# A change to a kernel

A Trainium2 kernel in raw Bass. Each change is traced through the code before it is run; then its result is given, and at the end why.

## The inputs

From the reference program:

~~~python
kernel_name = 'mk_dlrm_tower_d1_rec_r8_aa4b4a'
~~~

The reference program's inputs, by name, type and shape:

~~~text
dense_ctx: float32 [1024, 16]
ids: int32 [1024, 32]
tbl_0: float32 [12500, 32]
tbl_1: float32 [1000, 32]
tbl_2: float32 [125000, 32]
tbl_3: float32 [1250, 32]
tbl_4: float32 [125000, 32]
tbl_5: float32 [1250, 32]
tbl_6: float32 [1000, 32]
tbl_7: float32 [1250, 32]
tbl_8: float32 [1000, 32]
tbl_9: float32 [125000, 32]
tbl_10: float32 [125000, 32]
tbl_11: float32 [125000, 32]
tbl_12: float32 [1000, 32]
tbl_13: float32 [12500, 32]
tbl_14: float32 [1250, 32]
tbl_15: float32 [12500, 32]
tbl_16: float32 [125000, 32]
tbl_17: float32 [12500, 32]
tbl_18: float32 [12500, 32]
tbl_19: float32 [12500, 32]
tbl_20: float32 [12500, 32]
tbl_21: float32 [1000, 32]
tbl_22: float32 [12500, 32]
tbl_23: float32 [1000, 32]
tbl_24: float32 [12500, 32]
tbl_25: float32 [1250, 32]
tbl_26: float32 [12500, 32]
tbl_27: float32 [1000, 32]
tbl_28: float32 [1250, 32]
tbl_29: float32 [1250, 32]
tbl_30: float32 [1250, 32]
tbl_31: float32 [1250, 32]
W_top1: float32 [272, 512]
b_top1: float32 [512]
W_top2: float32 [512, 256]
b_top2: float32 [256]
W_top3: float32 [256, 1]
L0_rec_filter_0: float32 [1, 1024, 128]
L0_rec_filter_1: float32 [1, 4096, 128]
~~~

## The kernel

This version passes the check below.

~~~python
from contextlib import ExitStack
from typing import NamedTuple
import numpy as np
import concourse.bass as bass
from concourse import mybir
P = 128
F32 = mybir.dt.float32
F32R = mybir.dt.float32r
I32 = mybir.dt.int32
U32 = mybir.dt.uint32
ALU = mybir.AluOpType
ACT = mybir.ActivationFunctionType
AX = mybir.AxisListType.X
FIELDS = 32
DIM = 32
BATCH = 1024
UNITS = 128
DENSE = 16
HID1, HID2 = 512, 256
BTILES = BATCH // P
QD = 4
QUADS = DIM // QD
ITERS = BTILES * QUADS
LAST_SHIFT = FIELDS // 2
SHIFTS = P // FIELDS
CHUNKS = LAST_SHIFT // SHIFTS + 1
LAST_ROWS = FIELDS // 2
ROUNDS = CHUNKS + 2
GROUP = 4
STEPS = QD * FIELDS // GROUP
BANKS = STEPS // 2
TILE_BANKS = BANKS // QD
MACS = BANKS * GROUP
SLOTS = 8
POOL_OPS = 6
MLP_PE, MLP_ACT = 4, 9
class Quad(NamedTuple):
    n: object
    bt: object
    q: object
    prepares: bool
    mixes: bool
    sums: bool
    opens: bool
    closes: bool
def quads(engine):
    yield Quad(0, 0, 0, True, False, False, True, False)
    yield Quad(1, 0, 1, True, True, False, False, False)
    with engine.Fori(2, QUADS) as q:
        yield Quad(q, 0, q, True, True, True, False, False)
    with engine.Fori(1, BTILES) as bt:
        yield Quad(bt * QUADS, bt, 0, True, True, True, True, False)
        yield Quad(bt * QUADS + 1, bt, 1, True, True, True, False, True)
        with engine.Fori(2, QUADS) as q:
            yield Quad(bt * QUADS + q, bt, q, True, True, True, False, False)
    yield Quad(ITERS, BTILES, 0, False, True, True, True, False)
    yield Quad(ITERS + 1, BTILES, 1, False, False, True, False, True)
def wait(engine, semaphore, count):
    if isinstance(count, int) and count <= 0:
        return
    engine.wait_ge(semaphore, count)
def selection_matrices():
    s, m = np.divmod(np.arange(P), FIELDS)
    takes = [m] + [m + SHIFTS * t + s for t in range(CHUNKS)]
    ones = np.arange(FIELDS)[:, None, None] == np.stack(takes)[None] % FIELDS
    return np.ascontiguousarray(np.concatenate([ones, ones]).astype(np.float32))
def build_program(nc, dense, ids, tables, w1t, b1t, w2t, b2t, w3t, filter0, filter1, selection, out):
    ctx = ExitStack()
    with ctx:
        def sb(name, shape, dt=F32):
            return ctx.enter_context(nc.sbuf_tensor(name, shape, dt))
        def ps(name):
            return ctx.enter_context(nc.psum_tensor(name, [P, 512], F32))
        def sem(name):
            return ctx.enter_context(nc.semaphore(name))
        ids_sb = sb("ids_sb", [P, BTILES, FIELDS], I32)
        idx_now = sb("idx_now", [P, FIELDS], I32)
        e_land = sb("e_land", [P, FIELDS, DIM])
        e_cur = sb("e_cur", [P, DIM, FIELDS])
        e_quad = sb("e_quad", [P, QD, SHIFTS, FIELDS])
        parts = sb("parts", [2 * FIELDS, 512], F32R)
        select_raw = sb("select_raw", [2 * FIELDS, CHUNKS + 1, P])
        select = sb("select", [2 * FIELDS, CHUNKS + 1, P], F32R)
        x0 = sb("x0", [P, QD, FIELDS])
        ident = sb("ident", [P, P])
        fold_a = sb("fold_a", [P, CHUNKS, UNITS])
        fold_b = sb("fold_b", [P, CHUNKS, UNITS])
        w0 = sb("w0", [P, CHUNKS, UNITS])
        base_t = sb("base_t", [P, 512])
        pairs = sb("pairs", [P, 2, 512])
        cur1 = sb("cur1", [P, 512])
        cur1_hi = sb("cur1_hi", [P, 512], F32R)
        cur1_lo = sb("cur1_lo", [P, 512], F32R)
        w1_raw = sb("w1_raw", [P, FIELDS * UNITS])
        w1_hi = sb("w1_hi", [P, FIELDS * UNITS], F32R)
        w1_lo = sb("w1_lo", [P, FIELDS * UNITS], F32R)
        mac = sb("mac", [P, 2, 2, UNITS])
        prod = sb("prod", [P, SLOTS, GROUP * UNITS])
        sum_a = sb("sum_a", [P, GROUP * UNITS])
        sum_b = sb("sum_b", [P, GROUP * UNITS])
        sum_c = sb("sum_c", [P, 2 * UNITS])
        sum_d = sb("sum_d", [P, 2 * UNITS])
        cur2 = sb("cur2", [P, QD, UNITS])
        acc1 = sb("acc1", [P, QD, P])
        acc2 = sb("acc2", [P, QD, UNITS])
        sum1 = sb("sum1", [P, P])
        sum2 = sb("sum2", [P, UNITS])
        dense_sb = sb("dense_sb", [P, BTILES, DENSE])
        dense_now = sb("dense_now", [P, DENSE])
        in2_t = sb("in2_t", [P, P])
        in3_t = sb("in3_t", [DENSE, P])
        top1 = sb("top1", [P, 2, HID1])
        top1_d = sb("top1_d", [DENSE, HID1])
        top2 = sb("top2", [P, HID1 // P, HID2])
        top3 = sb("top3", [P, HID2 // P])
        bias1 = sb("bias1", [P, HID1 // P])
        bias2 = sb("bias2", [P, HID2 // P])
        h1_t = sb("h1_t", [P, HID1 // P, P])
        h2_t = sb("h2_t", [P, HID2 // P, P])
        y_sb = sb("y_sb", [1, BATCH])
        mix = [ps(f"mix{i}") for i in range(4)]
        trans = [ps(f"trans{i}") for i in range(2)]
        cur1_ps = ps("cur1_ps")
        mlp_ps = ps("mlp_ps")
        ids_loaded = sem("ids_loaded")
        idx_ready = sem("idx_ready")
        gathered = sem("gathered")
        land_copied = sem("land_copied")
        fold_loaded = sem("fold_loaded")
        fold_zeroed = sem("fold_zeroed")
        select_loaded = sem("select_loaded")
        select_ready = sem("select_ready")
        w0_ready = sem("w0_ready")
        w1_loaded = [sem(f"w1_loaded{i}") for i in range(4)]
        w1_hi_ready = sem("w1_hi_ready")
        w1_lo_ready = sem("w1_lo_ready")
        mlp_loaded = sem("mlp_loaded")
        dense_loaded = sem("dense_loaded")
        ident_steps = sem("ident_steps")
        quad_staged = sem("quad_staged")
        x0_staged = sem("x0_staged")
        transposed = sem("transposed")
        parts_high = sem("parts_high")
        parts_ready = sem("parts_ready")
        base_ready = sem("base_ready")
        pairs_ready = sem("pairs_ready")
        layer1_done = sem("layer1_done")
        cur1_ready = sem("cur1_ready")
        hi_ready = sem("hi_ready")
        lo_ready = sem("lo_ready")
        mix_done = sem("mix_done")
        macs_done = sem("macs_done")
        prods_done = sem("prods_done")
        pool_done = sem("pool_done")
        acc1_added = sem("acc1_added")
        acc1_closed = sem("acc1_closed")
        acc1_zeroed = sem("acc1_zeroed")
        acc2_added = sem("acc2_added")
        acc2_closed = sem("acc2_closed")
        acc2_zeroed = sem("acc2_zeroed")
        dense_ready = sem("dense_ready")
        mlp_pe = sem("mlp_pe")
        mlp_act = sem("mlp_act")
        stored = sem("stored")
        block = ctx.enter_context(nc.Block())
        w1_view = filter1[0].rearrange("(h m) n -> m h n", m=UNITS)
        w0_view = filter0[0]
        W1_PART = FIELDS * UNITS // 4
        def fold_loads():
            for shift in range(LAST_SHIFT + 1):
                t, s = divmod(shift, SHIFTS)
                count = FIELDS if shift < LAST_SHIFT else LAST_ROWS
                for m0, m1, turn in ((0, min(count, FIELDS - shift), 0), (FIELDS - shift, count, FIELDS)):
                    if m0 >= m1:
                        continue
                    a0 = (m0 + shift - turn) * FIELDS + m0
                    b0 = m0 * FIELDS + m0 + shift - turn
                    span = (m1 - m0 - 1) * (FIELDS + 1) + 1
                    rows = slice(FIELDS * s + m0, FIELDS * s + m1)
                    yield fold_a[rows, t, :], w0_view[a0:a0 + span:FIELDS + 1, :]
                    if shift:
                        yield fold_b[rows, t, :], w0_view[b0:b0 + span:FIELDS + 1, :]
        N_FOLD = len(list(fold_loads()))
        @block.sync
        def _(sp):
            sp.dma_start(ids_sb[:], ids.rearrange("(t p) f -> p t f", p=P)).then_inc(ids_loaded, 16)
            sp.dma_start(select_raw[:], selection).then_inc(select_loaded, 16)
            for dst, src in fold_loads():
                sp.dma_start(dst, src).then_inc(fold_loaded, 16)
            sp.dma_start(dense_sb[:], dense.rearrange("(t p) c -> p t c", p=P)).then_inc(dense_loaded, 16)
            sp.dma_start(top1[:], w1t[0:2 * P, :].rearrange("(k p) n -> p k n", p=P)).then_inc(mlp_loaded, 16)
            sp.dma_start(top1_d[:], w1t[2 * P:2 * P + DENSE, :]).then_inc(mlp_loaded, 16)
            sp.dma_start(top2[:], w2t.rearrange("(k p) n -> p k n", p=P)).then_inc(mlp_loaded, 16)
            with nc.allow_non_contiguous_dma(reason="a few hundred words"):
                sp.dma_start(top3[:], w3t.rearrange("(k p) o -> p (k o)", p=P)).then_inc(mlp_loaded, 16)
                sp.dma_start(bias1[:], b1t.rearrange("(k p) -> p k", p=P)).then_inc(mlp_loaded, 16)
                sp.dma_start(bias2[:], b2t.rearrange("(k p) -> p k", p=P)).then_inc(mlp_loaded, 16)
            sp.wait_ge(mlp_act, 1 + MLP_ACT * BTILES)
            sp.dma_start(out.rearrange("b o -> o b"), y_sb[:]).then_inc(stored, 16)
            sp.wait_ge(stored, 16)
        @block.gpsimd
        def _(pool):
            def set_indices(bt):
                nc.gpsimd.tensor_copy(idx_now[:], ids_sb[:, bt, :]).then_inc(idx_ready, 1)
                pool.wait_ge(idx_ready, bt + 1)
            def gather(f):
                nc.gpsimd.indirect_dma_start(
                    out=e_land[:, f, :], out_offset=None, in_=tables[f],
                    in_offset=bass.IndirectOffsetOnAxis(ap=idx_now[:, f:f + 1].bitcast(U32), axis=0),
                ).then_inc(gathered, 16)
            pool.wait_ge(ids_loaded, 16)
            set_indices(0)
            for f in range(FIELDS):
                gather(f)
            nc.gpsimd.memset(ident[:], 0.0).then_inc(ident_steps, 1)
            pool.wait_ge(ident_steps, 1)
            nc.gpsimd.affine_select(out=ident[:], in_=ident[:], compare_op=ALU.not_equal, fill=1.0,
                                    base=0, pattern=[[-1, P]], channel_multiplier=1).then_inc(ident_steps, 1)
            def add_products(quad, j):
                tile = (quad.n - 1) * QD + j
                ops = tile * POOL_OPS
                slot = [(j * TILE_BANKS + i) % SLOTS for i in range(TILE_BANKS)]
                wait(pool, pool_done, ops - POOL_OPS + 3)
                pool.wait_ge(prods_done, tile * 16 + 2 * GROUP)
                nc.gpsimd.tensor_tensor(sum_a[:], prod[:, slot[0], :], prod[:, slot[1], :],
                                        ALU.add).then_inc(pool_done, 1)
                pool.wait_ge(prods_done, tile * 16 + 4 * GROUP)
                nc.gpsimd.tensor_tensor(sum_b[:], prod[:, slot[2], :], prod[:, slot[3], :],
                                        ALU.add).then_inc(pool_done, 1)
                pool.wait_ge(pool_done, ops + 2)
                nc.gpsimd.tensor_tensor(sum_a[:], sum_a[:], sum_b[:], ALU.add).then_inc(pool_done, 1)
                pool.wait_ge(pool_done, ops + 3)
                nc.gpsimd.tensor_tensor(sum_c[:], sum_a[:, 0:2 * UNITS], sum_a[:, 2 * UNITS:],
                                        ALU.add).then_inc(pool_done, 1)
                pool.wait_ge(pool_done, ops + 4)
                pool.wait_ge(macs_done, (tile + 1) * 16)
                nc.gpsimd.tensor_tensor(sum_d[:], sum_c[:], mac[:, j % 2, :, :].rearrange("p a n -> p (a n)"),
                                        ALU.add).then_inc(pool_done, 1)
                pool.wait_ge(pool_done, ops + 5)
                if j == 0:
                    if not isinstance(quad.n, int) or quad.n > 1:
                        pool.wait_ge(acc2_added, quad.n)
                nc.gpsimd.tensor_tensor(cur2[:, j, :], sum_d[:, 0:UNITS], sum_d[:, UNITS:],
                                        ALU.add).then_inc(pool_done, 1)
            def mix_quad(quad, fields):
                for j in range(QD):
                    add_products(quad, j)
                    for f in fields[j::QD]:
                        gather(f)
            def mix_batch_tile(bt, gathers):
                for q in range(QUADS):
                    if gathers and q == 0:
                        pool.wait_ge(land_copied, bt + 1)
                        pool.wait_ge(gathered, 16 * FIELDS * (bt + 1))
                        set_indices(bt + 1)
                    fields = list(range(2 * q * QD, 2 * (q + 1) * QD)) if gathers and q < QUADS // 2 else []
                    mix_quad(Quad(bt * QUADS + q + 1, bt, q, True, True, True, False, False), fields)
            mix_batch_tile(0, True)
            with pool.Fori(1, BTILES - 1) as bt:
                mix_batch_tile(bt, True)
            mix_batch_tile(BTILES - 1, False)
        @block.scalar
        def _(act):
            for i in range(4):
                part = slice(i * W1_PART, (i + 1) * W1_PART)
                act.dma_start(w1_raw[:, part].rearrange("p (h n) -> p h n", n=UNITS),
                              w1_view[:, i * FIELDS // 4:(i + 1) * FIELDS // 4, :]).then_inc(w1_loaded[i], 16)
            act.wait_ge(select_loaded, 16)
            nc.scalar.activation(select[:], select_raw[:], ACT.Copy).then_inc(select_ready, 1)
            for i in range(4):
                part = slice(i * W1_PART, (i + 1) * W1_PART)
                act.wait_ge(w1_loaded[i], 16)
                nc.scalar.activation(w1_hi[:, part], w1_raw[:, part], ACT.Copy).then_inc(w1_hi_ready, 1)
            act.sem_inc(mlp_act, 1)
            act.wait_ge(mlp_loaded, 16 * 6)
            def multiply(quad, a):
                n = quad.n
                bank = (n - 1) * BANKS + a
                j = a // TILE_BANKS
                if a == 0 or a == BANKS // 2:
                    act.wait_ge(x0_staged, 2 * n - 1 if a == 0 else 2 * n)
                act.wait_ge(mix_done, (n - 1) * STEPS + 2 * a + 2)
                wait(act, pool_done, ((n - 1) * QD + j - 2) * POOL_OPS + (1 if a % TILE_BANKS < 2 else 2))
                for i in range(GROUP):
                    h = (a % TILE_BANKS) * 2 * GROUP + GROUP + i
                    nc.scalar.activation(prod[:, a % SLOTS, i * UNITS:(i + 1) * UNITS],
                                         mix[(2 * a + 1) % 4][:, i * UNITS:(i + 1) * UNITS], ACT.Copy,
                                         scale=x0[:, j, h:h + 1]).then_inc(prods_done, 1)
            def split_high(n, half):
                act.wait_ge(cur1_ready, n + 1)
                wait(act, mix_done, (n - 1) * STEPS + (half + 1) * STEPS // 2)
                cols = slice(half * 256, half * 256 + 256)
                nc.scalar.activation(cur1_hi[:, cols], cur1[:, cols], ACT.Copy).then_inc(hi_ready, 1)
            def round_fields(n):
                act.wait_ge(transposed, n * ROUNDS + 1)
                nc.scalar.activation(parts[:], trans[0][0:2 * FIELDS, :], ACT.Copy).then_inc(parts_high, 1)
            def copy_base(n):
                act.wait_ge(transposed, n * ROUNDS + 2)
                wait(act, pairs_ready, n * CHUNKS)
                nc.scalar.activation(base_t[:], trans[1][:], ACT.Copy).then_inc(base_ready, 1)
            def finish_layer1(n):
                act.wait_ge(layer1_done, (n + 1) * CHUNKS)
                wait(act, lo_ready, 2 * n)
                wait(act, acc1_added, n)
                wait(act, hi_ready, 2 * n)
                nc.scalar.activation(cur1[:], cur1_ps[:], ACT.Relu).then_inc(cur1_ready, 1)
                split_high(n, 0)
            def mlp_stage(bt, k):
                u = bt - 1
                act.wait_ge(mlp_pe, 1 + u * MLP_PE + k + 1)
                if k == 0:
                    nc.scalar.activation(in2_t[:], mlp_ps[:, 0:P], ACT.Copy).then_inc(mlp_act, 1)
                    nc.scalar.activation(in3_t[:], mlp_ps[0:DENSE, P:2 * P], ACT.Copy).then_inc(mlp_act, 1)
                elif k == 1:
                    for c in range(HID1 // P):
                        nc.scalar.activation(h1_t[:, c, :], mlp_ps[:, c * P:(c + 1) * P], ACT.Relu,
                                             bias=bias1[:, c:c + 1]).then_inc(mlp_act, 1)
                elif k == 2:
                    for c in range(HID2 // P):
                        nc.scalar.activation(h2_t[:, c, :], mlp_ps[:, c * P:(c + 1) * P], ACT.Relu,
                                             bias=bias2[:, c:c + 1]).then_inc(mlp_act, 1)
                else:
                    nc.scalar.activation(y_sb[0:1, bass.ds(u * P, P)], mlp_ps[0:1, 0:P],
                                         ACT.Copy).then_inc(mlp_act, 1)
            for quad in quads(act):
                n = quad.n
                if not quad.mixes:
                    if quad.prepares:
                        round_fields(n)
                        copy_base(n)
                        finish_layer1(n)
                    else:
                        for k in range(MLP_PE):
                            mlp_stage(quad.bt, k)
                    continue
                for a in range(BANKS):
                    multiply(quad, a)
                    if a == 1:
                        split_high(n - 1, 1)
                    if quad.prepares and a == 2:
                        round_fields(n)
                    if quad.prepares and a == 5:
                        copy_base(n)
                    if quad.prepares and a == 12:
                        finish_layer1(n)
                    if quad.closes and a in (8, 10, 12, 14):
                        mlp_stage(quad.bt, (a - 8) // 2)
        @block.vector
        def _(dve):
            nc.vector.memset(fold_b[0:FIELDS, 0, :], 0.0).then_inc(fold_zeroed, 1)
            nc.vector.memset(acc1[:], 0.0).then_inc(acc1_zeroed, 1)
            nc.vector.memset(acc2[:], 0.0).then_inc(acc2_zeroed, 1)
            dve.sem_inc(acc2_added, 1)
            dve.wait_ge(fold_loaded, 16 * N_FOLD)
            dve.wait_ge(fold_zeroed, 1)
            nc.vector.tensor_tensor(w0[:, 0:4, :], fold_a[:, 0:4, :], fold_b[:, 0:4, :],
                                    ALU.add).then_inc(w0_ready, 1)
            nc.vector.tensor_tensor(w0[0:LAST_ROWS, 4, :], fold_a[0:LAST_ROWS, 4, :], fold_b[0:LAST_ROWS, 4, :],
                                    ALU.add).then_inc(w0_ready, 1)
            for i in range(4):
                part = slice(i * W1_PART, (i + 1) * W1_PART)
                dve.wait_ge(w1_hi_ready, i + 1)
                nc.vector.tensor_tensor(w1_lo[:, part], w1_raw[:, part], w1_hi[:, part].bitcast(F32),
                                        ALU.subtract).then_inc(w1_lo_ready, 1)
            dve.wait_ge(dense_loaded, 16)
            def open_batch_tile(bt):
                dve.wait_ge(gathered, 16 * FIELDS * (bt + 1))
                wait(dve, quad_staged, bt * QUADS)
                nc.vector.tensor_copy(e_cur[:],
                                      e_land[:].rearrange("p f d -> p d f")).then_inc(land_copied, 1)
            def stage_quad(quad):
                n = quad.n
                dve.wait_ge(land_copied, quad.bt + 1)
                wait(dve, transposed, (n - 1) * ROUNDS + 1)
                wait(dve, x0_staged, 2 * n)
                now = e_cur[:, bass.ds(quad.q * QD, QD), :].unsqueeze(2)
                nc.vector.tensor_copy(e_quad[:], now.to_broadcast((P, QD, SHIFTS, FIELDS))).then_inc(quad_staged, 1)
            def split_fields(n):
                dve.wait_ge(parts_high, n + 1)
                low = slice(FIELDS, 2 * FIELDS)
                nc.vector.tensor_tensor(parts[low, :], trans[0][low, :], parts[low, :].bitcast(F32),
                                        ALU.subtract).then_inc(parts_ready, 1)
            def stage_x0(n, half):
                dve.wait_ge(quad_staged, n + 1)
                wait(dve, prods_done, (n - 1) * MACS + (half + 1) * MACS // 2)
                wait(dve, macs_done, (n - 1) * MACS + (half + 1) * MACS // 2)
                nc.vector.tensor_copy(x0[:, 2 * half:2 * half + 2, :],
                                      e_quad[:, 2 * half:2 * half + 2, 0, :]).then_inc(x0_staged, 1)
            def multiply_pairs(n, t):
                rows = P if t < CHUNKS - 1 else LAST_ROWS
                dve.wait_ge(transposed, n * ROUNDS + t + 3)
                if t == 0:
                    dve.wait_ge(base_ready, n + 1)
                wait(dve, layer1_done, n * CHUNKS + max(t - 1, 0))
                nc.vector.tensor_tensor(pairs[0:rows, t % 2, :], trans[t % 2][0:rows, :],
                                        base_t[0:rows, :], ALU.mult).then_inc(pairs_ready, 1)
            def split_low(n, half):
                dve.wait_ge(hi_ready, 2 * n + half + 1)
                wait(dve, mix_done, (n - 1) * STEPS + (half + 1) * STEPS // 2)
                cols = slice(half * 256, half * 256 + 256)
                nc.vector.tensor_tensor(cur1_lo[:, cols], cur1[:, cols], cur1_hi[:, cols].bitcast(F32),
                                        ALU.subtract).then_inc(lo_ready, 1)
            def add_acc1(n, bt):
                dve.wait_ge(cur1_ready, n + 1)
                dve.wait_ge(acc1_zeroed, bt + 1)
                wait(dve, acc1_added, n)
                flat = acc1[:].rearrange("p j b -> p (j b)")
                nc.vector.tensor_tensor(flat, flat, cur1[:], ALU.add).then_inc(acc1_added, 1)
            def close_acc1(bt):
                dve.wait_ge(acc1_added, bt * QUADS)
                dve.wait_ge(mlp_pe, 1 + MLP_PE * (bt - 1))
                nc.vector.tensor_reduce(sum1[:], acc1[:].rearrange("p j b -> p b j"), AX,
                                        ALU.add).then_inc(acc1_closed, 1)
                if not isinstance(bt, int):
                    dve.wait_ge(acc1_closed, bt)
                    nc.vector.memset(acc1[:], 0.0).then_inc(acc1_zeroed, 1)
            def add_acc2(quad):
                n = quad.n
                dve.wait_ge(pool_done, (n - 1) * QD * POOL_OPS)
                dve.wait_ge(acc2_zeroed, quad.bt if quad.opens or quad.closes else quad.bt + 1)
                dve.wait_ge(acc2_added, n - 1)
                nc.vector.scalar_tensor_tensor(acc2[:], cur2[:], 0.0, acc2[:], ALU.max,
                                               ALU.add).then_inc(acc2_added, 1)
            def close_acc2(n, bt):
                dve.wait_ge(acc2_added, n)
                dve.wait_ge(mlp_pe, 1 + MLP_PE * (bt - 1))
                nc.vector.tensor_reduce(sum2[:], acc2[:].rearrange("p j n -> p n j"), AX,
                                        ALU.add).then_inc(acc2_closed, 1)
                nc.vector.tensor_copy(dense_now[:], dense_sb[:, bt - 1, :]).then_inc(dense_ready, 1)
                if not isinstance(bt, int):
                    dve.wait_ge(acc2_closed, bt)
                    nc.vector.memset(acc2[:], 0.0).then_inc(acc2_zeroed, 1)
            def multiply_add(n, e):
                j = e // TILE_BANKS
                if e == 0 or e == BANKS // 2:
                    dve.wait_ge(x0_staged, 2 * n - 1 if e == 0 else 2 * n)
                dve.wait_ge(mix_done, (n - 1) * STEPS + 2 * e + 1)
                if e % TILE_BANKS == 0:
                    wait(dve, pool_done, ((n - 1) * QD + j - 2) * POOL_OPS + 5)
                for i in range(GROUP):
                    k = (e % TILE_BANKS) * GROUP + i
                    h = (e % TILE_BANKS) * 2 * GROUP + i
                    src = mix[(2 * e) % 4][:, i * UNITS:(i + 1) * UNITS]
                    dst = mac[:, j % 2, i % 2, :]
                    scale = x0[:, j, h:h + 1]
                    if k < 2:
                        nc.vector.tensor_scalar(dst, src, scale, None, ALU.mult).then_inc(macs_done, 1)
                    else:
                        dve.wait_ge(macs_done, (n - 1) * MACS + e * GROUP + i - 1)
                        nc.vector.scalar_tensor_tensor(dst, src, scale, dst, ALU.mult,
                                                       ALU.add).then_inc(macs_done, 1)
            for quad in quads(dve):
                n = quad.n
                if not quad.mixes:
                    if quad.prepares:
                        open_batch_tile(0)
                        stage_quad(quad)
                        stage_x0(n, 0)
                        split_fields(n)
                        for t in range(CHUNKS):
                            multiply_pairs(n, t)
                        split_low(n, 0)
                        add_acc1(n, quad.bt)
                    else:
                        add_acc2(quad)
                        close_acc2(n, quad.bt)
                    continue
                for e in range(BANKS):
                    multiply_add(n, e)
                    if e == 0:
                        stage_x0(n - 1, 1)
                        if quad.opens:
                            if quad.prepares:
                                open_batch_tile(quad.bt)
                            close_acc1(quad.bt)
                        if quad.prepares:
                            stage_quad(quad)
                    if e == 2:
                        split_low(n - 1, 1)
                    if quad.sums and e == 5:
                        add_acc2(quad)
                        if quad.closes:
                            close_acc2(n, quad.bt)
                    if quad.prepares:
                        if e == 4:
                            split_fields(n)
                        if e in (6, 7, 8, 9, 10):
                            multiply_pairs(n, e - 6)
                        if e == 12:
                            stage_x0(n, 0)
                        if e == 14:
                            split_low(n, 0)
                        if e == 15:
                            add_acc1(n, quad.bt)
        @block.tensor
        def _(pe):
            def transpose_fields(n):
                pe.wait_ge(quad_staged, n + 1)
                wait(pe, pairs_ready, n * CHUNKS)
                for d in range(QD):
                    op = nc.tensor.transpose(trans[0][:, d * P:(d + 1) * P],
                                             e_quad[:, d, :, :].rearrange("p c f -> p (c f)"), ident[:])
                op.then_inc(transposed, 1)
            def place_fields(n, r):
                if r == 1:
                    pe.wait_ge(parts_ready, n + 1)
                    wait(pe, pairs_ready, n * CHUNKS - 1)
                elif r == 3:
                    pe.wait_ge(base_ready, n + 1)
                elif r > 3:
                    pe.wait_ge(pairs_ready, n * CHUNKS + r - 3)
                nc.tensor.matmul(trans[r % 2][:], select[:, r - 1, :], parts[:],
                                 start=True, stop=True).then_inc(transposed, 1)
            def layer1(n, t):
                rows = LAST_ROWS if t == CHUNKS - 1 else P
                pe.wait_ge(pairs_ready, n * CHUNKS + t + 1)
                if t == 0:
                    wait(pe, cur1_ready, n)
                nc.tensor.matmul(cur1_ps[:], w0[0:rows, t, :], pairs[0:rows, t % 2, :],
                                 start=(t == 0), stop=(t == CHUNKS - 1)).then_inc(layer1_done, 1)
            def layer2(n, s):
                j, k = divmod(s, STEPS // QD)
                if k == 0 and j % 2 == 0:
                    pe.wait_ge(lo_ready, 2 * n - 1 if j == 0 else 2 * n)
                bank = (n - 1) * BANKS + s // 2
                wait(pe, prods_done if s % 2 else macs_done, (bank - 1) * GROUP)
                hi, lo = cur1_hi[:, j * P:(j + 1) * P], cur1_lo[:, j * P:(j + 1) * P]
                cols = slice(k * GROUP * UNITS, (k + 1) * GROUP * UNITS)
                nc.tensor.matmul(mix[s % 4][:], hi, w1_hi[:, cols], start=True, stop=False)
                nc.tensor.matmul(mix[s % 4][:], hi, w1_lo[:, cols], start=False, stop=False)
                nc.tensor.matmul(mix[s % 4][:], lo, w1_hi[:, cols], start=False, stop=True).then_inc(mix_done, 1)
            def mlp_stage(bt, k):
                u = bt - 1
                if k == 0:
                    pe.wait_ge(acc2_closed, bt)
                    pe.wait_ge(dense_ready, bt)
                    pe.wait_ge(mlp_act, 1 + u * MLP_ACT)
                    nc.tensor.transpose(mlp_ps[:, 0:P], sum2[:], ident[:])
                    nc.tensor.transpose(mlp_ps[0:DENSE, P:2 * P], dense_now[:], ident[:]).then_inc(mlp_pe, 1)
                elif k == 1:
                    pe.wait_ge(acc1_closed, bt)
                    pe.wait_ge(mlp_act, 1 + u * MLP_ACT + 2)
                    for c in range(HID1 // P):
                        cols = slice(c * P, (c + 1) * P)
                        nc.tensor.matmul(mlp_ps[:, cols], top1[:, 0, cols], sum1[:], start=True, stop=False)
                        nc.tensor.matmul(mlp_ps[:, cols], top1[:, 1, cols], in2_t[:], start=False, stop=False)
                        op = nc.tensor.matmul(mlp_ps[:, cols], top1_d[:, cols], in3_t[:], start=False, stop=True)
                    op.then_inc(mlp_pe, 1)
                elif k == 2:
                    pe.wait_ge(mlp_act, 1 + u * MLP_ACT + 6)
                    for c in range(HID2 // P):
                        cols = slice(c * P, (c + 1) * P)
                        for i in range(HID1 // P):
                            op = nc.tensor.matmul(mlp_ps[:, cols], top2[:, i, cols], h1_t[:, i, :],
                                                  start=(i == 0), stop=(i == HID1 // P - 1))
                    op.then_inc(mlp_pe, 1)
                else:
                    pe.wait_ge(mlp_act, 1 + u * MLP_ACT + 8)
                    for i in range(HID2 // P):
                        op = nc.tensor.matmul(mlp_ps[0:1, 0:P], top3[:, i:i + 1], h2_t[:, i, :],
                                              start=(i == 0), stop=(i == HID2 // P - 1))
                    op.then_inc(mlp_pe, 1)
            ROUND_AT = {5: 0, 10: 1, 11: 2, 14: 3, 17: 4, 19: 5, 21: 6}
            LAYER1_AT = {18: 0, 20: 1, 22: 2, 24: 3, 26: 4}
            MLP_AT = {17: 0, 20: 1, 24: 2, 28: 3}
            pe.sem_inc(mlp_pe, 1)
            pe.wait_ge(ident_steps, 2)
            for quad in quads(pe):
                n = quad.n
                if not quad.mixes:
                    if quad.prepares:
                        pe.wait_ge(w0_ready, 2)
                        transpose_fields(n)
                        pe.wait_ge(select_ready, 1)
                        for r in range(1, ROUNDS):
                            place_fields(n, r)
                            if r >= 3:
                                layer1(n, r - 3)
                        layer1(n, CHUNKS - 1)
                        pe.wait_ge(w1_lo_ready, 4)
                        pe.wait_ge(mlp_loaded, 16 * 6)
                    else:
                        for k in range(MLP_PE):
                            mlp_stage(quad.bt, k)
                    continue
                for s in range(STEPS):
                    if quad.prepares and s in ROUND_AT:
                        if ROUND_AT[s] == 0:
                            transpose_fields(n)
                        else:
                            place_fields(n, ROUND_AT[s])
                    if quad.prepares and s in LAYER1_AT:
                        layer1(n, LAYER1_AT[s])
                    if quad.closes and s in MLP_AT:
                        mlp_stage(quad.bt, MLP_AT[s])
                    layer2(n, s)
def kernel(**inputs):
    import concourse.bacc as bacc
    from concourse.bass_utils import run_bass_kernel_spmd
    nc = bacc.Bacc("TRN2", target_bir_lowering=False, num_devices=1)
    names = (["dense_ctx", "ids"] + [f"tbl_{f}" for f in range(FIELDS)]
             + ["W_top1", "b_top1", "W_top2", "b_top2", "W_top3", "L0_rec_filter_0", "L0_rec_filter_1"])
    arrays, aps = {}, {}
    for name in names:
        a = np.ascontiguousarray(inputs[name])
        arrays[f"in_{name}"] = a
        aps[name] = nc.dram_tensor(f"in_{name}", a.shape, mybir.dt.from_np(a.dtype), kind="ExternalInput").ap()
    arrays["selection"] = selection_matrices()
    selection = nc.dram_tensor("selection", arrays["selection"].shape, F32, kind="ExternalInput").ap()
    out = nc.dram_tensor("out_y", (BATCH, 1), F32, kind="ExternalOutput").ap()
    build_program(nc, aps["dense_ctx"], aps["ids"], [aps[f"tbl_{f}"] for f in range(FIELDS)],
                  aps["W_top1"], aps["b_top1"], aps["W_top2"], aps["b_top2"], aps["W_top3"],
                  aps["L0_rec_filter_0"], aps["L0_rec_filter_1"], selection, out)
    result = run_bass_kernel_spmd(nc, [arrays], core_ids=[0])
    return result.results[0]["out_y"]
~~~

## The check

Each version is built for the chip and then run in the instruction-level simulator with its race detector on. The run must end, and the outputs must be finite and agree with the reference within bounds. A version can fail by a data race, a semaphore race, a deadlock, NaN or inf, wrong values, a read of memory that it has not written, or a refusal by the build. The simulator fills memory that was never written with NaN and refuses most reads of bytes that still belong to an earlier tile. The race detector takes semaphore waits and drains, with what follows from them, as order. Queue order serves between TensorE's matmuls and transposes, except in the row-tile case below; on another engine it does not order a compute instruction's write after an earlier compute instruction's read, whatever the distance. It also counts as data races, when nothing orders them, two engines on one PSUM bank and 32-partition quadrant, reads included; two matmuls from different row tiles of one tiling mode into one bank and quadrant; and two Pool instructions in which different Q7 cores both read or both write the same 16 partitions, the cores being counted from each operand's start partition. A wait on an engine's compute instruction covers its earlier compute instructions. Most reads of SBUF or PSUM bytes last written under another tensor's name are refused, padding included.

## Change 1, to the kernel above

~~~diff
--- before.py
+++ after.py
@@ -34,6 +34,13 @@
 SLOTS = 8
 POOL_OPS = 6
 MLP_PE, MLP_ACT = 4, 9
+ROUND_AT = [6, 11, 12, 15, 18, 20, 22]
+LAYER1_AT = [19, 21, 23, 25, 27]
+MLP_PE_AT = [17, 20, 24, 28]
+X0_HIGH_AT, HIGH1_AT, ROUND_FIELDS_AT, COPY_BASE_AT, X0_LOW_AT, FINISH_AT = 0, 1, 3, 6, 12, 13
+MLP_ACT_AT = [9, 11, 13, 15]
+OPEN_AT, LOW1_AT, SPLIT_AT, ACC2_AT, ACC1_AT, LOW0_AT = 0, 2, 4, 5, 3, 14
+PAIRS_AT = [6, 7, 8, 9, 10]
 class Quad(NamedTuple):
     n: object
     bt: object
@@ -97,9 +104,7 @@
         mac = sb("mac", [P, 2, 2, UNITS])
         prod = sb("prod", [P, SLOTS, GROUP * UNITS])
         sum_a = sb("sum_a", [P, GROUP * UNITS])
-        sum_b = sb("sum_b", [P, GROUP * UNITS])
         sum_c = sb("sum_c", [P, 2 * UNITS])
-        sum_d = sb("sum_d", [P, 2 * UNITS])
         cur2 = sb("cur2", [P, QD, UNITS])
         acc1 = sb("acc1", [P, QD, P])
         acc2 = sb("acc2", [P, QD, UNITS])
@@ -219,41 +224,42 @@
             def add_products(quad, j):
                 tile = (quad.n - 1) * QD + j
                 ops = tile * POOL_OPS
-                slot = [(j * TILE_BANKS + i) % SLOTS for i in range(TILE_BANKS)]
+                slot = [prod[:, (j * TILE_BANKS + i) % SLOTS, :] for i in range(TILE_BANKS)]
+                pool.wait_ge(prods_done, tile * 16 + 3 * GROUP)
                 wait(pool, pool_done, ops - POOL_OPS + 3)
-                pool.wait_ge(prods_done, tile * 16 + 2 * GROUP)
-                nc.gpsimd.tensor_tensor(sum_a[:], prod[:, slot[0], :], prod[:, slot[1], :],
+                nc.gpsimd.tensor_tensor(sum_a[:], slot[1], slot[2], ALU.add).then_inc(pool_done, 1)
+                pool.wait_ge(prods_done, tile * 16 + 4 * GROUP)
+                pool.wait_ge(pool_done, ops + 1)
+                nc.gpsimd.tensor_tensor(sum_a[:], sum_a[:], slot[3], ALU.add).then_inc(pool_done, 1)
+                pool.wait_ge(pool_done, ops + 2)
+                nc.gpsimd.tensor_tensor(sum_c[:], sum_a[:, 0:2 * UNITS], sum_a[:, 2 * UNITS:],
                                         ALU.add).then_inc(pool_done, 1)
-                pool.wait_ge(prods_done, tile * 16 + 4 * GROUP)
-                nc.gpsimd.tensor_tensor(sum_b[:], prod[:, slot[2], :], prod[:, slot[3], :],
-                                        ALU.add).then_inc(pool_done, 1)
-                pool.wait_ge(pool_done, ops + 2)
-                nc.gpsimd.tensor_tensor(sum_a[:], sum_a[:], sum_b[:], ALU.add).then_inc(pool_done, 1)
                 pool.wait_ge(pool_done, ops + 3)
-                nc.gpsimd.tensor_tensor(sum_c[:], sum_a[:, 0:2 * UNITS], sum_a[:, 2 * UNITS:],
+                nc.gpsimd.tensor_tensor(sum_c[:], sum_c[:], slot[0][:, 2 * UNITS:],
                                         ALU.add).then_inc(pool_done, 1)
                 pool.wait_ge(pool_done, ops + 4)
                 pool.wait_ge(macs_done, (tile + 1) * 16)
-                nc.gpsimd.tensor_tensor(sum_d[:], sum_c[:], mac[:, j % 2, :, :].rearrange("p a n -> p (a n)"),
+                nc.gpsimd.tensor_tensor(sum_c[:], sum_c[:], mac[:, j % 2, :, :].rearrange("p a n -> p (a n)"),
                                         ALU.add).then_inc(pool_done, 1)
                 pool.wait_ge(pool_done, ops + 5)
-                if j == 0:
-                    if not isinstance(quad.n, int) or quad.n > 1:
-                        pool.wait_ge(acc2_added, quad.n)
-                nc.gpsimd.tensor_tensor(cur2[:, j, :], sum_d[:, 0:UNITS], sum_d[:, UNITS:],
+                if j == 0 and (not isinstance(quad.n, int) or quad.n > 1):
+                    pool.wait_ge(acc2_added, quad.n)
+                nc.gpsimd.tensor_tensor(cur2[:, j, :], sum_c[:, 0:UNITS], sum_c[:, UNITS:],
                                         ALU.add).then_inc(pool_done, 1)
             def mix_quad(quad, fields):
                 for j in range(QD):
                     add_products(quad, j)
                     for f in fields[j::QD]:
                         gather(f)
+            FIELDS_AT = [list(range(FIELDS))[i * FIELDS // (QUADS - 1):(i + 1) * FIELDS // (QUADS - 1)]
+                         for i in range(QUADS - 1)] + [[]]
             def mix_batch_tile(bt, gathers):
                 for q in range(QUADS):
                     if gathers and q == 0:
                         pool.wait_ge(land_copied, bt + 1)
                         pool.wait_ge(gathered, 16 * FIELDS * (bt + 1))
                         set_indices(bt + 1)
-                    fields = list(range(2 * q * QD, 2 * (q + 1) * QD)) if gathers and q < QUADS // 2 else []
+                    fields = FIELDS_AT[q] if gathers else []
                     mix_quad(Quad(bt * QUADS + q + 1, bt, q, True, True, True, False, False), fields)
             mix_batch_tile(0, True)
             with pool.Fori(1, BTILES - 1) as bt:
@@ -279,13 +285,27 @@
                 j = a // TILE_BANKS
                 if a == 0 or a == BANKS // 2:
                     act.wait_ge(x0_staged, 2 * n - 1 if a == 0 else 2 * n)
-                act.wait_ge(mix_done, (n - 1) * STEPS + 2 * a + 2)
-                wait(act, pool_done, ((n - 1) * QD + j - 2) * POOL_OPS + (1 if a % TILE_BANKS < 2 else 2))
+                act.wait_ge(mix_done, (n - 1) * STEPS + 2 * a + 1)
+                wait(act, pool_done, ((n - 1) * QD + j - 2) * POOL_OPS + (5, 1, 1, 2)[a % TILE_BANKS])
                 for i in range(GROUP):
-                    h = (a % TILE_BANKS) * 2 * GROUP + GROUP + i
+                    h = (a % TILE_BANKS) * 2 * GROUP + i
                     nc.scalar.activation(prod[:, a % SLOTS, i * UNITS:(i + 1) * UNITS],
-                                         mix[(2 * a + 1) % 4][:, i * UNITS:(i + 1) * UNITS], ACT.Copy,
+                                         mix[(2 * a) % 4][:, i * UNITS:(i + 1) * UNITS], ACT.Copy,
                                          scale=x0[:, j, h:h + 1]).then_inc(prods_done, 1)
+            def stage_quad(quad):
+                n = quad.n
+                act.wait_ge(land_copied, quad.bt + 1)
+                wait(act, transposed, (n - 1) * ROUNDS + 1)
+                wait(act, x0_staged, 2 * n)
+                now = e_cur[:, bass.ds(quad.q * QD, QD), :].unsqueeze(2)
+                nc.scalar.activation(e_quad[:], now.to_broadcast((P, QD, SHIFTS, FIELDS)),
+                                     ACT.Copy).then_inc(quad_staged, 1)
+            def stage_x0(n, half):
+                act.wait_ge(quad_staged, n + 1)
+                wait(act, prods_done, (n - 1) * MACS + (half + 1) * MACS // 2)
+                wait(act, macs_done, (n - 1) * MACS + (half + 1) * MACS // 2)
+                nc.scalar.activation(x0[:, 2 * half:2 * half + 2, :], e_quad[:, 2 * half:2 * half + 2, 0, :],
+                                     ACT.Copy).then_inc(x0_staged, 1)
             def split_high(n, half):
                 act.wait_ge(cur1_ready, n + 1)
                 wait(act, mix_done, (n - 1) * STEPS + (half + 1) * STEPS // 2)
@@ -326,7 +346,9 @@
                 n = quad.n
                 if not quad.mixes:
                     if quad.prepares:
+                        stage_quad(quad)
                         round_fields(n)
+                        stage_x0(n, 0)
                         copy_base(n)
                         finish_layer1(n)
                     else:
@@ -335,16 +357,23 @@
                     continue
                 for a in range(BANKS):
                     multiply(quad, a)
-                    if a == 1:
+                    if a == X0_HIGH_AT:
+                        stage_x0(n - 1, 1)
+                        if quad.prepares:
+                            stage_quad(quad)
+                    if a == HIGH1_AT:
                         split_high(n - 1, 1)
-                    if quad.prepares and a == 2:
-                        round_fields(n)
-                    if quad.prepares and a == 5:
-                        copy_base(n)
-                    if quad.prepares and a == 12:
-                        finish_layer1(n)
-                    if quad.closes and a in (8, 10, 12, 14):
-                        mlp_stage(quad.bt, (a - 8) // 2)
+                    if quad.prepares:
+                        if a == ROUND_FIELDS_AT:
+                            round_fields(n)
+                        if a == COPY_BASE_AT:
+                            copy_base(n)
+                        if a == X0_LOW_AT:
+                            stage_x0(n, 0)
+                        if a == FINISH_AT:
+                            finish_layer1(n)
+                    if quad.closes and a in MLP_ACT_AT:
+                        mlp_stage(quad.bt, MLP_ACT_AT.index(a))
         @block.vector
         def _(dve):
             nc.vector.memset(fold_b[0:FIELDS, 0, :], 0.0).then_inc(fold_zeroed, 1)
@@ -368,24 +397,11 @@
                 wait(dve, quad_staged, bt * QUADS)
                 nc.vector.tensor_copy(e_cur[:],
                                       e_land[:].rearrange("p f d -> p d f")).then_inc(land_copied, 1)
-            def stage_quad(quad):
-                n = quad.n
-                dve.wait_ge(land_copied, quad.bt + 1)
-                wait(dve, transposed, (n - 1) * ROUNDS + 1)
-                wait(dve, x0_staged, 2 * n)
-                now = e_cur[:, bass.ds(quad.q * QD, QD), :].unsqueeze(2)
-                nc.vector.tensor_copy(e_quad[:], now.to_broadcast((P, QD, SHIFTS, FIELDS))).then_inc(quad_staged, 1)
             def split_fields(n):
                 dve.wait_ge(parts_high, n + 1)
                 low = slice(FIELDS, 2 * FIELDS)
                 nc.vector.tensor_tensor(parts[low, :], trans[0][low, :], parts[low, :].bitcast(F32),
                                         ALU.subtract).then_inc(parts_ready, 1)
-            def stage_x0(n, half):
-                dve.wait_ge(quad_staged, n + 1)
-                wait(dve, prods_done, (n - 1) * MACS + (half + 1) * MACS // 2)
-                wait(dve, macs_done, (n - 1) * MACS + (half + 1) * MACS // 2)
-                nc.vector.tensor_copy(x0[:, 2 * half:2 * half + 2, :],
-                                      e_quad[:, 2 * half:2 * half + 2, 0, :]).then_inc(x0_staged, 1)
             def multiply_pairs(n, t):
                 rows = P if t < CHUNKS - 1 else LAST_ROWS
                 dve.wait_ge(transposed, n * ROUNDS + t + 3)
@@ -400,9 +416,9 @@
                 cols = slice(half * 256, half * 256 + 256)
                 nc.vector.tensor_tensor(cur1_lo[:, cols], cur1[:, cols], cur1_hi[:, cols].bitcast(F32),
                                         ALU.subtract).then_inc(lo_ready, 1)
-            def add_acc1(n, bt):
+            def add_acc1(n, zeroed):
                 dve.wait_ge(cur1_ready, n + 1)
-                dve.wait_ge(acc1_zeroed, bt + 1)
+                dve.wait_ge(acc1_zeroed, zeroed)
                 wait(dve, acc1_added, n)
                 flat = acc1[:].rearrange("p j b -> p (j b)")
                 nc.vector.tensor_tensor(flat, flat, cur1[:], ALU.add).then_inc(acc1_added, 1)
@@ -434,17 +450,20 @@
                 j = e // TILE_BANKS
                 if e == 0 or e == BANKS // 2:
                     dve.wait_ge(x0_staged, 2 * n - 1 if e == 0 else 2 * n)
-                dve.wait_ge(mix_done, (n - 1) * STEPS + 2 * e + 1)
+                dve.wait_ge(mix_done, (n - 1) * STEPS + 2 * e + 2)
                 if e % TILE_BANKS == 0:
                     wait(dve, pool_done, ((n - 1) * QD + j - 2) * POOL_OPS + 5)
                 for i in range(GROUP):
                     k = (e % TILE_BANKS) * GROUP + i
-                    h = (e % TILE_BANKS) * 2 * GROUP + i
-                    src = mix[(2 * e) % 4][:, i * UNITS:(i + 1) * UNITS]
+                    h = (e % TILE_BANKS) * 2 * GROUP + GROUP + i
+                    src = mix[(2 * e + 1) % 4][:, i * UNITS:(i + 1) * UNITS]
                     dst = mac[:, j % 2, i % 2, :]
                     scale = x0[:, j, h:h + 1]
                     if k < 2:
-                        nc.vector.tensor_scalar(dst, src, scale, None, ALU.mult).then_inc(macs_done, 1)
+                        dve.wait_ge(prods_done, ((n - 1) * QD + j) * 16 + k + 1)
+                        first = prod[:, (j * TILE_BANKS) % SLOTS, k * UNITS:(k + 1) * UNITS]
+                        nc.vector.scalar_tensor_tensor(dst, src, scale, first, ALU.mult,
+                                                       ALU.add).then_inc(macs_done, 1)
                     else:
                         dve.wait_ge(macs_done, (n - 1) * MACS + e * GROUP + i - 1)
                         nc.vector.scalar_tensor_tensor(dst, src, scale, dst, ALU.mult,
@@ -454,44 +473,35 @@
                 if not quad.mixes:
                     if quad.prepares:
                         open_batch_tile(0)
-                        stage_quad(quad)
-                        stage_x0(n, 0)
                         split_fields(n)
                         for t in range(CHUNKS):
                             multiply_pairs(n, t)
                         split_low(n, 0)
-                        add_acc1(n, quad.bt)
                     else:
                         add_acc2(quad)
                         close_acc2(n, quad.bt)
                     continue
                 for e in range(BANKS):
+                    if e == OPEN_AT and quad.opens and quad.prepares:
+                        open_batch_tile(quad.bt)
                     multiply_add(n, e)
-                    if e == 0:
-                        stage_x0(n - 1, 1)
+                    if e == LOW1_AT:
+                        split_low(n - 1, 1)
+                    if e == ACC1_AT:
+                        add_acc1(n - 1, quad.bt if quad.opens else quad.bt + 1)
                         if quad.opens:
-                            if quad.prepares:
-                                open_batch_tile(quad.bt)
                             close_acc1(quad.bt)
-                        if quad.prepares:
-                            stage_quad(quad)
-                    if e == 2:
-                        split_low(n - 1, 1)
-                    if quad.sums and e == 5:
+                    if quad.sums and e == ACC2_AT:
                         add_acc2(quad)
                         if quad.closes:
                             close_acc2(n, quad.bt)
                     if quad.prepares:
-                        if e == 4:
+                        if e == SPLIT_AT:
                             split_fields(n)
-                        if e in (6, 7, 8, 9, 10):
-                            multiply_pairs(n, e - 6)
-                        if e == 12:
-                            stage_x0(n, 0)
-                        if e == 14:
+                        if e in PAIRS_AT:
+                            multiply_pairs(n, PAIRS_AT.index(e))
+                        if e == LOW0_AT:
                             split_low(n, 0)
-                        if e == 15:
-                            add_acc1(n, quad.bt)
         @block.tensor
         def _(pe):
             def transpose_fields(n):
@@ -560,9 +570,6 @@
                         op = nc.tensor.matmul(mlp_ps[0:1, 0:P], top3[:, i:i + 1], h2_t[:, i, :],
                                               start=(i == 0), stop=(i == HID2 // P - 1))
                     op.then_inc(mlp_pe, 1)
-            ROUND_AT = {5: 0, 10: 1, 11: 2, 14: 3, 17: 4, 19: 5, 21: 6}
-            LAYER1_AT = {18: 0, 20: 1, 22: 2, 24: 3, 26: 4}
-            MLP_AT = {17: 0, 20: 1, 24: 2, 28: 3}
             pe.sem_inc(mlp_pe, 1)
             pe.wait_ge(ident_steps, 2)
             for quad in quads(pe):
@@ -585,14 +592,14 @@
                     continue
                 for s in range(STEPS):
                     if quad.prepares and s in ROUND_AT:
-                        if ROUND_AT[s] == 0:
+                        if s == ROUND_AT[0]:
                             transpose_fields(n)
                         else:
-                            place_fields(n, ROUND_AT[s])
+                            place_fields(n, ROUND_AT.index(s))
                     if quad.prepares and s in LAYER1_AT:
-                        layer1(n, LAYER1_AT[s])
-                    if quad.closes and s in MLP_AT:
-                        mlp_stage(quad.bt, MLP_AT[s])
+                        layer1(n, LAYER1_AT.index(s))
+                    if quad.closes and s in MLP_PE_AT:
+                        mlp_stage(quad.bt, MLP_PE_AT.index(s))
                     layer2(n, s)
 def kernel(**inputs):
     import concourse.bacc as bacc
~~~

### Trace

1. The hunks, in order.
 - Constants: new schedule lists for PE, ACT and DVE.
 - Buffers: `sum_b` and `sum_d` removed.
 - Pool `add_products`: sums slots 1, 2, 3 and the upper half of slot 0, then `mac`, using `sum_a`, `sum_c`, `pool_done`. `FIELDS_AT` spreads the gathers over 7 quads.
 - ACT `multiply`: now reads `mix[(2*a)%4]`, waits `mix_done` 2a+1, and uses pool thresholds (5,1,1,2).
 - ACT gains `stage_quad` and `stage_x0`, which write `e_quad` and `x0`. Its loop is rescheduled.
 - DVE: both staging helpers removed, and `add_acc1` takes a threshold.
 - DVE `multiply_add`: now reads `mix[(2*e+1)%4]`, waits `mix_done` 2e+2, and takes its first addends from `prod`.
 - DVE loop: `open_batch_tile` first, `add_acc1(n-1)` at e=3.
 - PE: old dicts removed, lookups by `.index`. No hunk alters `layer2`.

2. Pool sums. Each tile still makes six increments.
 - Tile 0: op 1 waits `prods_done` 12 and reads slots 1 and 2. Op 2 waits 16 and reads slot 3. Op 3 folds `sum_a` into `sum_c`. Op 4 adds `slot[0][:, 2*UNITS:]`, which is 256 columns. Op 5 waits `macs_done` 16, and op 6 writes `cur2`.
 - Does the next tile overwrite `sum_a` too soon? `wait(pool, pool_done, ops - POOL_OPS + 3)` covers op 3, the last reader.
 - `sum_c` is rewritten by op 3 after a wait on ops+2, which includes the earlier tile's op 6.
 - Both chains close on those waits.

3. Reuse of `prod` slots. ACT at a%4==0 waits for count 5 of tile j-2. Op 4 has then read the upper half of slot 0, and op 5 had waited for all 16 macs, so DVE's reads of the lower half are finished. Slots 1 and 2 need op 1, and slot 3 needs op 2. The tuple (5,1,1,2) matches.

4. DVE's first addends. For k=0 and 1 the wait is `prods_done` tile*16+k+1, exactly the activation that wrote those 128 columns. The operands are one PSUM tensor, an SBUF pointer scalar and one SBUF tensor, which respects the one-PSUM-input limit. The sum includes columns 0 and 1 of slot 0 once, and pool adds columns 2 and 3 once. The arithmetic is complete.

5. Staging on ACT, first trip.
 - n=0: `stage_quad` waits `land_copied` 1, raised by DVE's `open_batch_tile(0)`. PE transposes on `quad_staged` 1, then `round_fields`, `split_fields` and the placements follow.
 - n=1: after a=0, `stage_x0(0,1)` raises `x0_staged` to 2. `stage_quad(1)` waits `transposed` 1 and `x0_staged` 2. Both can be met.
 - The activation operand has partitions plus dimensions 4, 4, 32, and the destination has the same shape. It is SBUF to SBUF, which ScalarE can read and write.

6. Does the new schedule deadlock? Middle of n=1:
 - PE s=6 transposes, and ACT a=3 rounds. DVE e=4 (needing step 9) splits, and PE s=11 places.
 - ACT a=6 (needing step 12) copies the base before PE s=15 needs it.
 - DVE e=9 waits `layer1_done` 5+2, produced before PE's step 21. PE step 20 needs only macs through e=8.
 - DVE e=10 waits for layer-1 part 2 at s=23. Step 22 needs macs through e=9.
 - ACT a=13 waits for part 4 at s=27, reachable with e=11 done. It also waits `acc1_added` 1, supplied by `add_acc1(0)` at DVE e=3.
 No cycle appears.

7. Batch opening. At n=8, DVE waits for the second set of 32 gathers before e=0. Pool issues the last of them at q=6, during quad 7, whose products and macs are already issued by ACT and DVE. Pool's `acc2_added` 7 comes from quad 7's e=5. This closes. `e_cur` is overwritten only after `quad_staged` 8, the last ACT read of the old tile.

8. Now the PSUM reuse, since the consumers of even and odd steps were exchanged. The unchanged line in `layer2` is `wait(pe, prods_done if s % 2 else macs_done, (bank - 1) * GROUP)`. It assumes that odd steps are drained by ACT and even steps by DVE.
 - After the change ACT reads `mix[(2 * a) % 4]`, which even steps write. DVE reads `mix[(2 * e + 1) % 4]`, which odd steps write.
 - Does the wait on the other engine still imply the right reader by some chain?

9. n=1, s=4, by hand.
 - `bank` = 2, so PE waits `macs_done` ≥ 4 and then writes `mix[0]` with `start=True`.
 - The previous contents of `mix[0]` came from s=0. They are read by ACT's a=0, in four activations that raise `prods_done` to 1, 2, 3, 4.
 - `macs_done` = 4 means DVE e=0 finished reading `mix[1]`. DVE's only product waits there are for k=0 and k=1: `prods_done` 1 and 2.
 - Thus ACT's first two reads are ordered before PE, while the activations i=2 and i=3 are not.

10. Could an earlier PE wait cover them? Steps 0 to 3 at n=1 give thresholds of 0 or less, so they are skipped. The wait `prods_done` ≥ 4 belongs to s=5, after the write. The `lo_ready` wait at j=0 predates this mixing. The first transpose in the loop is at s=6. After multiply e=0, DVE contributes nothing to `macs_done` 4 beyond its own macs. Nothing orders PE's write behind ACT's reads at i=2 and i=3.

11. Later steps. s=6 waits `macs_done` 8, from e=1. DVE e=1 waits on no product, so the reads of `mix[2]` by a=1 are also uncovered there. PE did wait `prods_done` 4 at s=5, which covers only a=0. In the odd direction, s=5 waits `prods_done` 4 before writing `mix[1]`. Its DVE reads happen to be covered by PE's own s=4 wait on `macs_done` 4, so the odd steps close. The even steps remain open throughout.

12. The Trainium skill's PSUM page says that a TensorE write and a ScalarE read of one bank and quadrant at once is a collision. Here the two are also a plain write after read on the same bytes, with no semaphore between them.

13. Forecast: the unordered pair exists from the first mixing quad, independent of timing luck, and no build fault, deadlock or arithmetic fault was found ahead of it. The race detector should report a data race between the `layer2` matmul at s=4 into `mix[0]` and ACT's product reads of `mix[0]`.

Verdict before the run: it fails with a data race (chance of passing: 3 in 100).

### Result

The version failed with a data race.

~~~text
PsumBankConflict: PSUM bank conflict (core 0): PE WRITE(mix0) and the earlier Activation READ(mix0) both use PSUM bank 0, partitions 0-31, and nothing orders them: the earlier instruction is Activation instruction #19 and engine PE is only synchronized with Activation instructions through #17.
Prior Instruction I-2703 : ACT Activation out=[dt.float32@prod_set+384:[[4096, 128], [1, 128]]] in=[dt.float32@mix0_set+384:[[512, 128], [1, 128]], 0, dt.float32@x0_set+3:[[128, 128], [1, 1]], 0] func=ActivationFunctionType.Copy  update:S[prods_done]++1
Current Instruction I-6109 :  PE Matmult wait:S[macs_done]>=4 out=[dt.float32@mix0_set:[[512, 128], [1, 512]]] in=[dt.float32r@w1_hi_set+2048:[[4096, 128], [1, 512]], dt.float32r@cur1_hi_set:[[512, 128], [1, 128]]] start_tensor_calc=True stop_tensor_calc=False tile_size=(128, 128) tile_position=(0, 0) 
~~~

## Trying a fix

Step 9 found this: `Matmult` I-6109 into `mix0` waits only `macs_done` 4, which orders Activations through #17; I-2703, #19, reads columns from 384 (i=3). The exchanged consumers left `layer2`'s semaphore choice stale. Even steps must wait on `prods_done`, odd steps on `macs_done`, with counts kept.

~~~diff
--- before.py
+++ after.py
@@ -534,5 +534,5 @@
                     pe.wait_ge(lo_ready, 2 * n - 1 if j == 0 else 2 * n)
                 bank = (n - 1) * BANKS + s // 2
-                wait(pe, prods_done if s % 2 else macs_done, (bank - 1) * GROUP)
+                wait(pe, macs_done if s % 2 else prods_done, (bank - 1) * GROUP)
                 hi, lo = cur1_hi[:, j * P:(j + 1) * P], cur1_lo[:, j * P:(j + 1) * P]
                 cols = slice(k * GROUP * UNITS, (k + 1) * GROUP * UNITS)
~~~

Step s overwrites the bank filled at s-4; `(bank - 1) * GROUP` on the actual reader's semaphore counts all four reads, at s=4 and across quads. Even steps now need a = s/2-2, odd ones e = (s-1)/2-2. Against the new lists, step 27 needs e=11 behind the last pair, and step 28 needs a=12, before `finish_layer1`; no cycle shows. The remaining risk is a fault in the dynamic loops that the first abort hid. Chance of passing: 90 in 100.

The patched version passed the check.

The run confirms that the swapped wait orders each `mix` bank's reuse behind its reader, and that the dynamic loops behind the first abort finish with values within bounds; the patched version was not run on a chip. The patch cures the fault and adds no order beyond what the reuse needs. It gives up no part of the change, and the printed code shows no other place to mend. The schedule and pool hunks were not tested alone.

## Why change 1 failed

The rule comes from the check: two engines on one PSUM bank and quadrant must be ordered, so the writer's waits before a bank's reuse must cover all the reader's reads, either by counting them or through a chain of other waits. Before the change DVE drained the even steps and ACT the odd ones, which is what the line in `layer2` assumed. The Trainium skill's PSUM page says that such a collision raises an error and mostly corrupts the read. On a chip the reads could therefore return wrong data whenever the write meets or overtakes them (not run).

The trace in hindsight. The forecast was right, and step 9 decided it.

Step 11 has one false claim, "The even steps remain open throughout". In a quad that prepares, `place_fields(n, 3)` at s=15 waits `base_ready` n+1, which ACT raises in `copy_base` after a=6. The write of `mix[0]` at s=16 is therefore ordered behind a=6's reads of step 12. Its example at s=6 stands, since nothing PE has waited for follows a=1.

The result settles the ordering doubt at s=4. It does not test the deadlock and pool checks of steps 2 to 7; the patched version's pass supports them in the simulator.

To carry over. When a change swaps which engine drains alternate PSUM banks, recheck the semaphore that the writer waits on before reusing each bank, and count how many of the new reader's increments the old wait really implies.
